# A change to a kernel

A Trainium2 kernel in raw Bass. Each change is traced through the code before it is run; then its result is given, and at the end why.

## The inputs

From the reference program:

~~~python
kernel_name = 'mk_early_fusion_embed_d4_tok_img768_r4_b00562'
~~~

The reference program's inputs, by name, type and shape:

~~~text
x: float32 [16, 3, 84, 84]
x_txt: int32 [16, 77]
L0_tok_conv_w: float32 [192, 3, 16, 16]
L0_tok_conv_b: float32 [192]
L0_tok_pos_table: float32 [1024, 192]
L0_txt_token_embeddings: float32 [50257, 192]
L0_attn_position_embeds: float32 [511, 192]
L0_attn_Wq: float32 [4, 48, 192]
L0_attn_Wk: float32 [4, 48, 192]
L0_attn_bk: float32 [768]
L0_attn_Wv: float32 [4, 48, 48]
L0_attn_bv: float32 [192]
L0_attn_r_kernel: float32 [192, 12, 64]
L0_attn_r_w_bias: float32 [12, 64]
L0_attn_r_r_bias: float32 [12, 64]
L0_attn_Wo: float32 [192, 192]
L0_attn_bo: float32 [192]
L0_attn_gamma: float32 [192]
L0_attn_beta: float32 [192]
L0_ffn_slots: float32 [64, 192]
L0_ffn_scale: float32 [64]
L0_ffn_fc1_weight: float32 [64, 192, 768]
L0_ffn_fc1_bias: float32 [64, 768]
L0_ffn_fc2_weight: float32 [64, 768, 192]
L0_ffn_fc2_bias: float32 [64, 192]
L0_ffn_norm_weight: float32 [192]
L1_attn_ln1_g: float32 [192]
L1_attn_ln1_b: float32 [192]
L1_attn_in_proj_w: float32 [192, 768]
L1_attn_conv_w: float32 [384, 4]
L1_attn_conv_b: float32 [384]
L1_attn_out_proj_w: float32 [384, 192]
L1_attn_ln2_g: float32 [192]
L1_attn_ln2_b: float32 [192]
L1_attn_qkv_w: float32 [192, 576]
L1_attn_qkv_b: float32 [576]
L1_attn_attn_proj_w: float32 [192, 192]
L1_attn_attn_proj_b: float32 [192]
L1_attn_ln3_g: float32 [192]
L1_attn_ln3_b: float32 [192]
L1_attn_ffn1_w: float32 [192, 768]
L1_attn_ffn1_b: float32 [768]
L1_attn_ffn2_w: float32 [768, 192]
L1_attn_ffn2_b: float32 [192]
L1_ffn_router_w: float32 [8, 192]
L1_ffn_w1: float32 [8, 512, 192]
L1_ffn_w2: float32 [8, 192, 512]
L2_attn_w_q: float32 [192, 768]
L2_attn_w_k: float32 [192, 768]
L2_attn_w_v: float32 [192, 768]
L2_attn_w_o: float32 [768, 192]
L2_attn_b_o: float32 [192]
L2_ffn_in_weight: float32 [768, 192]
L2_ffn_in_bias: float32 [768]
L2_ffn_out_weight: float32 [768, 192]
L3_attn_W_qkv: float32 [192, 576]
L3_attn_b_qkv: float32 [576]
L3_ffn_router_w: float32 [8, 192]
L3_ffn_w1: float32 [8, 192, 768]
L3_ffn_b1: float32 [8, 768]
L3_ffn_w2: float32 [8, 768, 192]
L3_ffn_b2: float32 [8, 192]
~~~

## The kernel

This version passes the check below. Parts that the changes do not touch are left out, as marked.

~~~python
from contextlib import ExitStack, contextmanager
import numpy as np
import concourse.bass as bass
from concourse import mybir
F32 = mybir.dt.float32
I32 = mybir.dt.int32
ACT = mybir.ActivationFunctionType
ALU = mybir.AluOpType
AX = mybir.AxisListType
NB = 16
T = 102
NPATCH = 25
D = 192
KD = 96
GB = 4
NG = NB // GB
TG = GB * T
HEADS = 12
HPU = 3
UPB = HEADS // HPU
TU = HPU * T
FF = 768
FT = FF // 128
NSLOT = 64
NE = 8
I1 = 512
INNER = 384
CT3 = INNER // 128
KCONV = 4
RING = 4
NREL = 2 * T - 1
VOCAB = 50257
KP = 768
EPS = 1e-5
POS_PAIRS = ((0, 1), (3, 4), (2, 6), (5, 9), (7, 8), (10, 11))
MARKS = tuple(range(8))
# ... lines 37 to 39 left out
SBANKS, TBANKS, OBANKS, XBANKS, FBANKS = (0, 1), (2, 3), (4, 5), (6, 7), (2, 3, 6, 7)
class Count:
    def __init__(self, who, notes):
        self.who, self.notes = who, notes
        self.total, self.turn, self.per = {}, {}, {}
        self.i = None
        self.loops = 0
        self.turns_of_banks = {}
    def now(self, name):
        n = self.total.get(name, 0) + self.turn.get(name, 0)
        per = self.per.get(name, 0)
        return n + self.i * per if self.i is not None and per else n
    def one(self, name, by=1):
        self.turn[name] = self.turn.get(name, 0) + by
        return by
    def take(self, name, by=1):
        self.one(name, by)
        return self.now(name)
    def bank(self, banks):
        n = self.turns_of_banks.get(banks, 0)
        self.turns_of_banks[banks] = n + 1
        return banks[n % len(banks)]
    def first_banks(self):
        self.turns_of_banks = {}
    def _settle(self, times):
        for name, n in self.turn.items():
            self.total[name] = self.total.get(name, 0) + n * times
        self.turn, self.per, self.turns_of_banks = {}, {}, {}
        self.i = None
    @contextmanager
    def loop(self, engine, times):
        self._settle(1)
        key = (self.who, self.loops)
        self.loops += 1
        self.per = dict(self.notes.get(key, {}))
        with engine.Fori(0, times) as i:
            self.i = i
            yield i
            self.notes[key] = dict(self.turn)
        self._settle(times)
def build(nc, t, out, scratch, flat, notes):
    ctx = ExitStack()
    with ctx:
        def sb(name, shape, dt=F32):
            return ctx.enter_context(nc.sbuf_tensor(name, shape, dt))
        sem = {}
        def signal(*names):
            for name in names:
                sem[name] = ctx.enter_context(nc.semaphore(name))
        H = sb("H", [T, NB, D])
        XN = sb("XN", [T, GB, D])
        X1 = sb("X1", [T, GB, D])
        XT = sb("XT", [KD, 2, TG])
        QT = sb("QT", [128, 6, TG])
        KT = sb("KT", [128, 6, TG])
        PB = [sb(f"PB{j}", [T, 4, T]) for j in range(2)]
        PT = [sb(f"PT{j}", [T, 4, T]) for j in range(2)]
        V = sb("V", [T, GB * HEADS * 65])
        ON = [sb(f"ON{j}", [T, FF]) for j in range(2)]
        OT = [sb(f"OT{j}", [128, 6, T]) for j in range(2)]
        HT = sb("HT", [128, FT, TG])
        W1B = [sb(f"W1_{r}", [KD + 1, 2, FF]) for r in range(RING)]
        W1 = [w[0:KD] for w in W1B]
        W2 = [sb(f"W2_{r}", [128, FT, D]) for r in range(RING)]
        SLOTS = sb("SLOTS", [128, 2 * 2 * NSLOT * NB + NB * T])
        YT = SLOTS[0:KD, 0:2048].rearrange("p (k s b) -> p k s b", k=2, s=NSLOT)
        Y2T = SLOTS[0:KD, 2048:4096].rearrange("p (k s b) -> p k s b", k=2, s=NSLOT)
        XA = SLOTS[0:T, 0:NB * D].rearrange("p (b d) -> p b d", b=NB)
        CT = SLOTS[0:NSLOT, 4096:4096 + NB * T].rearrange("p (b t) -> p b t", b=NB)
        per_slot = lambda buf: buf[:].rearrange("p h t -> p (h t)")[:, 0:GB * NSLOT].rearrange(
            "p (b s) -> p b s", b=GB)
        LG4, CW, DW = per_slot(PT[0]), per_slot(PB[1]), per_slot(PT[1])
        DP = PB[0][0:NSLOT, :, :]
        Y2 = [ON[j][0:NSLOT, 0:D] for j in range(2)]
        flat_of = lambda buf, parts, c0, c1: buf[0:parts].rearrange("p k t -> p (k t)")[:, c0:c1]
        XS = flat_of(KT, KD + 1, 0, 2 * 128).rearrange("p (k s b) -> p k s b", k=2, s=RING)
        HR = flat_of(QT, 128, 0, FF)
        YR = flat_of(QT, 128, FF, FF + D)
        HS = HT[:, :, 0:128]
        SL, SL2 = ON[0][0:NSLOT, D:2 * D], ON[1][0:NSLOT, D:2 * D]
        ident = sb("ident", [128, 128])
        ones = sb("ones", [128, 128])
        marked = sb("marked", [1, 8])
        amarked = sb("amarked", [1, 8])
        expo = sb("expo", [128, 2, GB])
        ST = sb("ST", [T, GB, 6])
        MV = sb("MV", [T, GB, 2])
        VE = sb("VE", [T, GB])
        RS = sb("RS", [T, GB])
        MX = sb("MX", [T, GB])
        SM = sb("SM", [T, GB])
        RC = sb("RC", [T, GB])
        TS = sb("TS", [T, GB])
        IDS = sb("IDS", [T, NB], I32)
        LG = sb("LG", [T, NB, NE])
        E1 = [QT[0:T, j, 0:NB * NE].rearrange("p (b e) -> p b e", b=NB) for j in range(6)]
        E2 = [sb(f"E2_{j}", [T, NB]) for j in range(3)]
        RUN = sb("RUN", [T, NE])
        ORDER = sb("ORDER", [T, NB, NE])
        WT8 = KT[0:NE, 0:4, :].rearrange("p k (b t) -> p (k b) t", b=4)
        AREA = sb("AREA", [128, 13620])
        def area():
            at = [0]
            def piece(parts, *shape):
                n = int(np.prod(shape))
                ap = AREA[0:parts, at[0]:at[0] + n]
                at[0] += n
                assert at[0] <= 13620
                if len(shape) == 2:
                    ap = ap.rearrange("p (a b) -> p a b", a=shape[0])
                elif len(shape) == 3:
                    ap = ap.rearrange("p (a b c) -> p a b c", a=shape[0], b=shape[1])
                return ap
            return piece
# ... lines 154 to 159 left out
        QR = a0(128, 6, TG)
        PR = a0(T, HEADS, NREL)
        POS = [a0(T, HEADS, T) for _ in range(2)]
# ... lines 163 to 170 left out
        XALL = a1(KD, 2, NB * T)
# ... lines 172 to 187 left out
        rt3, bb1, bb2 = a2(KD, 2, NE), a2(128, NE, FT), a2(NE, D)
        psum = [ctx.enter_context(nc.psum_tensor(f"bank{k}", [128, 512], F32)) for k in range(8)]
# ... lines 190 to 193 left out
        signal("patches_loaded", "ids_loaded", "words_loaded", "w0_loaded", "w1_loaded", "w2_loaded",
# ... lines 195 to 199 left out
               "xn_ready", "xn_taken",
               "xt_ready",
               "xt_copied",
               "scores_ready",
               "probs_in", "probs_ready",
               "exp_ready",
               "pr_ready", "pr_stored", "pos_loaded0", "pos_loaded1", "pos_used",
               "conv_ready", "gate_ready", "gated",
               "slot_in", "yt_ready", "slot_rows",
               "attn0_done", "attn1_done",
               "router_ready", "out_ready", "out_stored")
        block = ctx.enter_context(nc.Block())
        def head(buf, h, per_tile, dk, cols):
            unit, j = h // HPU, h % HPU
            p = (unit % per_tile) * (128 // per_tile)
            return buf[p:p + dk, (unit // per_tile) * HPU + j, cols]
        def cols(bb):
            return slice(bb * T, (bb + 1) * T)
        UNITS = GB * UPB
        STEPS = UNITS + 4
        def last_of(step):
            return step // UPB if 0 <= step < UNITS and step % UPB == UPB - 1 else None
        @block.sync
        def _(sp):
            at = Count("sp", notes)
            def load(dst, src, name):
                sp.dma_start(dst, src).then_inc(sem[name], at.one(name, 16))
# ... lines 227 to 245 left out
            for dst, name in ((SL, "slots"), (slS, "slot_scale"), (nw0, "norm_weight"), (fb2, "fc2_bias"), (rt1, "router1")):
                load(dst if name == "slots" else dst[:], t[name], "slots_loaded")
            def fill_w1(r, w1, rounds=1):
                sp.wait_ge(sem[f"w1_used{r}"], at.now(f"w1_used{r}"))
                at.one(f"w1_used{r}", rounds)
                sp.dma_start(W1B[r][0:w1.shape[0], :, 0:w1.shape[2]], w1).then_inc(sem[f"w1_loaded{r}"], 16)
            def fill_w2(r, w2):
                sp.wait_ge(sem[f"w2_used{r}"], at.now(f"w2_used{r}"))
                at.one(f"w2_used{r}")
                sp.dma_start(W2[r][:, 0:w2.shape[1], :], w2).then_inc(sem[f"w2_loaded{r}"], 16)
            def fill(r, w1, w2):
                fill_w1(r, w1, NG)
                fill_w2(r, w2)
            def fill_slots(first):
                for r in range(RING):
                    fill_w1(r, t["fc1"][bass.ds(first + r, 1)].rearrange("o p k f -> (o p) k f"))
                for r in range(RING):
                    fill_w2(r, t["fc2"][bass.ds(first + r, 1)].rearrange("o p k f -> (o p) k f"))
            fill_slots(0)
            with at.loop(sp, NG) as g:
                for bb in range(GB):
                    here = scratch[bass.ds(g * GB + bb, 1)].rearrange("o t n -> (o t) n")
                    sp.wait_ge(sem["pr_ready"], at.take("pr_ready"))
                    sp.dma_start(here, PR.rearrange("p h n -> p (h n)")
                                 ).then_inc(sem["pr_stored"], at.one("pr_stored", 16))
                    sp.wait_ge(sem["pr_stored"], at.now("pr_stored"))
                    if bb < 2:
                        sp.wait_ge(sem["pos_used"], at.now("pos_used"))
                    else:
                        sp.wait_ge(sem["pos_used"], at.take("pos_used"))
# ... lines 276 to 281 left out
            def load_area(pieces, name):
                for dst, src, p in pieces:
                    load(dst, t[src].rearrange("(k p) n -> p k n", p=p) if p else t[src], name)
# ... lines 285 to 297 left out
                    sp.wait_ge(sem["attn1_done"], 1)
# ... lines 299 to 311 left out
        def _(pool):
            at = Count("pool", notes)
            def step(ins):
                ins.then_inc(sem["pool_step"], at.one("pool_step"))
                pool.wait_ge(sem["pool_step"], at.now("pool_step"))
# ... lines 317 to 336 left out
            def power(half, rows=T, width=GB):
                pool.wait_ge(sem["power_in"], at.take("power_in"))
                pool.tensor_tensor(RS[0:rows, 0:width], VE[0:rows, 0:width], expo[0:rows, half, 0:width],
                                   ALU.pow).then_inc(sem["power_out"], at.one("power_out"))
            power(1, NSLOT, 1)
            def powers(n):
                for _ in range(n):
                    power(0)
# ... lines 345 to 357 left out
            with at.loop(pool, NSLOT // RING) as j:
                for r in range(RING):
                    pool.wait_ge(sem[f"w1_used{r}"], at.now(f"w1_used{r}"))
                    at.one(f"w1_used{r}")
                pool.tensor_copy(XS[0:KD, :, :, 0:NB], YT[:, :, bass.ds(j * RING, RING), :]
                                 ).then_inc(sem["slot_rows"], at.one("slot_rows"))
            step(pool.memset(wqk1, 0.0))
            pool.wait_ge(sem["w1_loaded"], 16 * W1_LOADS)
            for k in range(2):
                for q in range(2):
# ... lines 368 to 371 left out
            def gate():
                for c in range(CT3):
                    pool.wait_ge(sem["gate_ready"], at.take("gate_ready"))
                    pool.tensor_tensor(QT[:, c, :], HT[:, c, :], HT[:, 3 + c, :], ALU.mult
                                       ).then_inc(sem["gated"], at.one("gated"))
            powers(2)
            with at.loop(pool, NG - 1):
                powers(2)
                gate()
            powers(1)
            gate()
            with at.loop(pool, 2 * NG - 1):
                powers(1)
            def router_copies():
                def copy(g):
                    pool.wait_ge(sem["xt_ready"], at.take("xt_ready"))
                    pool.tensor_copy(XALL[:, :, bass.ds(g * TG, TG)], XT[:]
                                     ).then_inc(sem["xt_copied"], at.one("xt_copied"))
                powers(1)
                with at.loop(pool, NG - 1) as g:
                    powers(1)
                    copy(g)
                copy(NG - 1)
            router_copies()
            pool.memset(V[:], 1.0).then_inc(sem["constants_ready"], 1)
            with at.loop(pool, 3 * NG):
                powers(1)
            router_copies()
        @block.vector
        def _(dve):
            at = Count("dve", notes)
            at.one("yt_ready")
            tt, ts, stt = dve.tensor_tensor, dve.tensor_scalar, dve.scalar_tensor_tensor
            def step(ins):
                ins.then_inc(sem["vector_step"], at.one("vector_step"))
                dve.wait_ge(sem["vector_step"], at.now("vector_step"))
            def give(ins, name):
                ins.then_inc(sem[name], at.one(name))
            def full(k):
                dve.wait_ge(sem[f"bank_full{k}"], at.take(f"bank_full{k}"))
                return psum[k]
            def mark(name):
                n = at.bank(MARKS)
                give(dve.memset(marked[:, n:n + 1], 0.0), name)
            def free(ins, k):
                ins.then_inc(sem[f"bank_free{k}"], at.one(f"bank_free{k}"))
                dve.wait_ge(sem[f"bank_free{k}"], at.now(f"bank_free{k}"))
            def power(ins):
                give(ins, "power_in")
                dve.wait_ge(sem["power_out"], at.take("power_out"))
            def wide(ap, n):
                return ap.unsqueeze(2).to_broadcast([ap.shape[0], ap.shape[1], n])
            def layernorm(src, dst, eps=EPS, name=None):
# ... lines 425 to 433 left out
                if name:
                    dve.wait_ge(sem["xn_taken"], at.now(name))
                for bb in range(GB):
                    last = ts(dst(bb), src(bb), MV[:, bb, 0:1], RS[:, bb:bb + 1], ALU.subtract, ALU.mult)
                if name:
                    give(last, name)
                    dve.wait_ge(sem[name], at.now(name))
                else:
                    step(last)
            xn = lambda bb: XN[:, bb, :]
            x1 = lambda bb: X1[:, bb, :]
            def group(buf, g):
                return buf[:, bass.ds(g * GB, GB), :]
            def spread(v):
                return v.unsqueeze(1).to_broadcast([T, GB, D])
            def in_turns(prepare, consume, then):
                with at.loop(dve, NG - 1) as g:
                    prepare(g + 1)
                    consume(g)
                then()
                consume(NG - 1)
                at.first_banks()
            def a_of(g):
                return lambda bb: XA[:, bass.ds(g * GB + bb, 1), :].rearrange("p o d -> p (o d)")
            def h_of(g):
                return lambda bb: H[:, bass.ds(g * GB + bb, 1), :].rearrange("p o d -> p (o d)")
# ... lines 460 to 478 left out
            def norm_unit(n, dv):
                bb, unit = n // UPB, n % UPB
                k = at.bank(OBANKS)
                o = full(k)[0:T, 0:HPU * (dv + 1)].rearrange("p (h d) -> p h d", h=HPU)
                step(dve.reciprocal(RC[:, 0:HPU], o[:, :, dv]))
                on = ON[bb % 2][:, 0:HEADS * dv].rearrange("p (h d) -> p h d", d=dv)
                free(tt(on[:, HPU * unit:HPU * unit + HPU, :], o[:, :, 0:dv], wide(RC[:, 0:HPU], dv), ALU.mult), k)
            def attention(dv, pos, finish):
                for s in range(STEPS):
                    if s < UNITS:
                        softmax_unit(s, pos)
                    if 0 <= s - 2 < UNITS:
                        norm_unit(s - 2, dv)
                    if last_of(s - 4) is not None:
                        bb = last_of(s - 4)
                        k = at.bank(OBANKS)
                        finish(bb, full(k)[0:T, 0:D], k)
# ... lines 496 to 509 left out
            def pairs(consume):
                for first in range(0, GB, 2):
                    k = at.bank(OBANKS)
                    o = full(k)
                    last = None
                    for bb in (first, first + 1):
                        last = consume(bb, o[0:T, (bb - first) * D:(bb - first + 1) * D])
                    free(last, k)
# ... lines 518 to 538 left out
            def prepare_a0(g):
                layernorm(h_of(g), xn, name="xn_ready")
                step(tt(group(XA, g), XN[:], spread(bo0), ALU.add))
            def attend_0(g):
                values(V, 16, bv0)
                attention(16, True, lambda bb, o, k: free(tt(a_of(g)(bb), o, a_of(g)(bb), ALU.add), k))
                layernorm(a_of(g), a_of(g), eps=1e-9)
                step(tt(group(XA, g), group(XA, g), spread(gamma0), ALU.mult))
                step(tt(group(XA, g), group(XA, g), spread(beta0), ALU.add))
                step(tt(group(H, g), group(H, g), group(XA, g), ALU.add))
# ... lines 549 to 611 left out
            def prepare_c1(g):
                layernorm(h_of(g), a_of(g))
                layernorm(a_of(g), xn, name="xn_ready")
# ... lines 615 to 627 left out
            def prepare_a1(g):
                layernorm(a_of(g), xn, name="xn_ready")
                step(tt(group(XA, g), group(XA, g), spread(bp1), ALU.add))
            def attend_1(g):
                values(V, 16, bv1)
                attention(16, False, lambda bb, o, k: free(tt(a_of(g)(bb), a_of(g)(bb), o, ALU.add), k))
            def prepare_f1(g):
                layernorm(a_of(g), xn, name="xn_ready")
                step(tt(group(XA, g), group(XA, g), spread(bf2), ALU.add))
            def mlp_1(g):
                pairs(lambda bb, o: tt(a_of(g)(bb), a_of(g)(bb), o, ALU.add))
                step(tt(group(H, g), group(H, g), group(XA, g), ALU.add))
            def prepare_h(g):
                layernorm(h_of(g), xn, name="xn_ready")
# ... lines 642 to 646 left out
            def logits(g):
                k = at.bank(OBANKS)
                o = full(k)[0:T, 0:GB * NE].rearrange("p (b e) -> p b e", b=GB)
                free(dve.tensor_copy(LG[:, bass.ds(g * GB, GB), :], o), k)
            def probabilities():
                step(dve.tensor_reduce(E2[0][:], LG[:], AX.X, ALU.max))
                give(tt(E1[0], LG[:], wide(E2[0][:], NE), ALU.subtract), "probs_in")
                dve.wait_ge(sem["exp_ready"], at.take("exp_ready"))
                step(dve.tensor_reduce(E2[0][:], E1[0], AX.X, ALU.add))
                step(dve.reciprocal(E2[1][:], E2[0][:]))
                step(tt(E1[0], E1[0], wide(E2[1][:], NE), ALU.mult))
            def best_two():
                step(dve.tensor_copy(E1[2], E1[0]))
                for n in range(2):
                    step(dve.tensor_reduce(E2[0][:], E1[2], AX.X, ALU.max))
                    step(tt(E1[3], E1[2], wide(E2[0][:], NE), ALU.is_equal))
                    step(tt(E1[3], E1[3], ORDER[:], ALU.mult))
                    step(dve.tensor_reduce(E2[1][:], E1[3], AX.X, ALU.max))
                    step(tt(E1[4 + n], ORDER[:], wide(E2[1][:], NE), ALU.is_equal))
                    if n == 0:
                        step(stt(E1[2], E1[4], -2.0, E1[2], ALU.mult, ALU.add))
                step(tt(E1[4], E1[4], E1[5], ALU.add))
                step(tt(E1[1], E1[0], E1[4], ALU.mult))
            def share():
                step(dve.tensor_reduce(E2[0][:], E1[1], AX.X, ALU.add))
                step(dve.reciprocal(E2[1][:], E2[0][:]))
                step(tt(E1[1], E1[1], wide(E2[1][:], NE), ALU.mult))
            def experts():
                for e in range(NE):
                    with at.loop(dve, NG) as g:
                        for bb0 in range(0, GB, 2):
                            k = at.bank(OBANKS)
                            o = full(k)
                            for j in range(2):
                                w = E1[1][:, bass.ds(g * GB + bb0 + j, 1), e]
                                hh = h_of(g)(bb0 + j)
                                last = stt(hh, o[0:T, j * D:(j + 1) * D], w, hh, ALU.mult, ALU.add)
                            free(last, k)
                    mark(f"w2_used{e % RING}")
            in_turns(prepare_h, logits, lambda: None)
            probabilities()
            mark("router_ready")
            best_two()
            k = at.bank(OBANKS)
            o = full(k)[0:T, 0:NB * NE].rearrange("p (b e) -> p e b", e=NE)
            free(dve.tensor_reduce(RUN[:], o, AX.X, ALU.add), k)
            step(ts(RUN[:], RUN[:], -1.0, 1.0 - 0.9, ALU.add, ALU.mult))
            step(ts(RUN[:], RUN[:], 1.0, 0.01, ALU.add, ALU.add))
            step(dve.reciprocal(RUN[:], RUN[:]))
            step(tt(E1[1], E1[1], RUN[:].unsqueeze(1).to_broadcast([T, NB, NE]), ALU.mult))
            share()
            experts()
            dve.wait_ge(sem["w2_loaded"], 16 * W2_LOADS)
            dve.wait_ge(sem["constants_ready"], 2)
            def prepare_a2(g):
                layernorm(h_of(g), xn, name="xn_ready")
                step(tt(group(H, g), group(H, g), spread(bo2), ALU.add))
            def attend_2(g):
                values(V, 64, None)
                attention(64, False, lambda bb, o, k: free(tt(h_of(g)(bb), h_of(g)(bb), o, ALU.add), k))
            def mlp_2(g):
                pairs(lambda bb, o: tt(h_of(g)(bb), h_of(g)(bb), o, ALU.add))
# ... lines 709 to 725 left out
            in_turns(prepare_h, logits, lambda: None)
            probabilities()
            best_two()
            share()
            mark("router_ready")
            for first in range(0, NB, 2):
                k = at.bank(OBANKS)
                o = full(k)[0:T, 0:2 * D].rearrange("p (b d) -> p b d", b=2)
                free(tt(H[:, first:first + 2, :], H[:, first:first + 2, :], o, ALU.add), k)
            experts()
            for _ in range(NG):
                mark("out_ready")
        @block.scalar
        def _(act):
            at = Count("act", notes)
            activation = act.activation
            def give(ins, name):
                ins.then_inc(sem[name], at.one(name))
            def full(k):
                act.wait_ge(sem[f"bank_full{k}"], at.take(f"bank_full{k}"))
                return psum[k]
            def free(ins, k):
                give(ins, f"bank_free{k}")
            def mark(name):
                n = at.bank(MARKS)
                give(activation(amarked[:, n:n + 1], ident[0:1, 0:1], ACT.Copy), name)
            def turned(dst, scale=None, bias=None):
                for part in range(2):
                    k = at.bank(XBANKS)
                    src = full(k)[0:KD, 0:TG]
                    if scale is None:
                        free(activation(dst[:, part, :], src, ACT.Copy), k)
                    else:
                        free(activation(dst[:, part, :], src, ACT.Identity, scale=scale[:, part:part + 1],
                                        bias=bias[:, part:part + 1]), k)
            def hidden(tiles, func, bias, src_ready=None):
                for m in range(tiles):
                    k = at.bank(FBANKS)
                    src = full(k)[:, 0:TG]
                    free(activation(HT[:, m, :], src, func, bias=0.0 if bias is None else bias(m)), k)
            def exponentials(buf, scale=1.0, name="probs_ready"):
                act.wait_ge(sem["probs_in"], at.take("probs_in"))
                give(activation(buf, buf, ACT.Exp, scale=scale), name)
            def attention(dv, scale, pos=None):
                for s in range(STEPS):
                    if s < UNITS:
                        exponentials(PB[s % 2][:, 0:HPU, :], scale)
                    if 0 <= s - 1 < UNITS:
                        k = at.bank(TBANKS)
                        src = full(k)[0:T, 0:TU].rearrange("p (h t) -> p h t", h=HPU)
# ... lines 776 to 787 left out
            act.sem_inc(sem["yt_ready"], 1)
            act.wait_ge(sem["constants_ready"], 1)
            k = at.bank(XBANKS)
            src = full(k)[0:KD, 0:2 * NSLOT].rearrange("p (k s) -> p k s", k=2)
            free(activation(slT[:], src, ACT.Copy), k)
            act.wait_ge(sem["w0_loaded"], W0_LOADS)
            for p in range(6):
                k = at.bank(TBANKS)
                free(activation(RT[:, p, :], full(k)[:, 0:NREL], ACT.Copy), k)
            with at.loop(act, NG) as g:
# ... lines 798 to 806 left out
                def pos_rows():
                    act.wait_ge(sem["pr_stored"], at.now("pr_ready") * 16 + 16)
                    for h0, h1 in POS_PAIRS:
                        k = at.bank(XBANKS)
                        src = full(k)[0:T, 0:2 * NREL].rearrange("p (h n) -> p h n", h=2)
                        free(activation(PR[:, h0:h1 + 1:h1 - h0, 0:NREL], src, ACT.Copy), k)
                    mark("pr_ready")
# ... lines 814 to 835 left out
            for b in range(NB):
                k = at.bank(XBANKS)
                free(activation(Y2[b % 2], full(k)[0:NSLOT, 0:D], ACT.Copy), k)
            act.wait_ge(sem["w1_loaded"], 16 * W1_LOADS)
            act.wait_ge(sem["padded"], 1)
            with at.loop(act, NG) as g:
                turned(XT, g1[:, 0, :], b1[:, 0, :])
                for c in range(CT3):
                    k = at.bank(TBANKS)
                    free(activation(HT[:, 3 + c, :], full(k)[:, 0:TG], ACT.Silu), k)
                    act.wait_ge(sem["conv_ready"], at.take("conv_ready"))
                    give(activation(HT[:, c, :], HT[:, c, :], ACT.Silu), "gate_ready")
            with at.loop(act, NG) as g:
                turned(XT, g1[:, 1, :], b1[:, 1, :])
                for dst in range(6):
                    k = at.bank(XBANKS)
                    free(activation((QT, KT)[dst // 3][:, dst % 3, :], full(k)[:, 0:TG], ACT.Identity,
                                    bias=bqk1[:, dst:dst + 1]), k)
                attention(16, 0.25)
            with at.loop(act, NG) as g:
                turned(XT, g1[:, 2, :], b1[:, 2, :])
                hidden(FT, ACT.Gelu, lambda m: bf1[:, m:m + 1])
            def router_inputs():
                with at.loop(act, NG) as g:
                    turned(XT)
                    mark("xt_ready")
            router_inputs()
            exponentials(E1[0], name="exp_ready")
            for e in range(NE):
                with at.loop(act, NG) as g:
                    hidden(I1 // 128, ACT.Silu, None)
            act.wait_ge(sem["w2_loaded"], 16 * W2_LOADS)
            with at.loop(act, NG) as g:
                turned(XT)
                for buf in (QT, KT):
                    for p in range(6):
                        k = at.bank(XBANKS)
                        free(activation(buf[:, p, :], full(k)[:, 0:TG], ACT.Copy), k)
                attention(64, 0.125)
            with at.loop(act, NG) as g:
# ... lines 876 to 882 left out
                                    bias=bqk3[:, dst:dst + 1]), k)
            router_inputs()
            exponentials(E1[0], name="exp_ready")
            for first in range(0, NB, 4):
                k = at.bank(TBANKS)
                src = full(k)[0:NE, 0:TG].rearrange("p (b t) -> p b t", b=4)
                free(activation(WT8[:, first:first + 4, :], src, ACT.Copy), k)
            for e in range(NE):
                with at.loop(act, NG) as g:
                    hidden(FT, ACT.Gelu, lambda m: bb1[:, e, m:m + 1])
        @block.tensor
        def _(pe):
            at = Count("pe", notes)
            def claim(banks):
                k = at.bank(banks)
                pe.wait_ge(sem[f"bank_free{k}"], at.now(f"bank_full{k}") + 1)
                return k, psum[k]
            def filled(ins, k):
                ins.then_inc(sem[f"bank_full{k}"], at.one(f"bank_full{k}"))
                return k, at.now(f"bank_full{k}")
            def moved(*fillings):
                for k, n in fillings:
                    pe.wait_ge(sem[f"bank_free{k}"], n + 1)
            def product(dst, pieces):
                for n, (lhsT, rhs) in enumerate(pieces):
                    last = pe.matmul(dst, lhsT, rhs, start=n == 0, stop=n == len(pieces) - 1)
                    if n == 0 and len(pieces) > 1:
                        say_taken(last)
                return last
            fresh = []
            def say_taken(ins):
                if fresh:
                    fresh.clear()
                    ins.then_inc(sem["xn_taken"], 1)
            def turn_group(src):
                out = []
                for part in range(2):
                    k, p = claim(XBANKS)
                    for bb in range(GB):
                        last = pe.transpose(p[0:KD, cols(bb)], src[:, bb, part * KD:(part + 1) * KD],
                                            ident[0:T, 0:T])
                    out.append(filled(last, k))
                return out
            def xt():
                pe.wait_ge(sem["xn_ready"], at.take("xn_ready"))
                moved(*turn_group(XN))
                fresh.append(True)
            def two(w, n0, n1, x=XT):
                return [(w[:, part, n0:n1], x[:, part, :]) for part in range(2)]
            def token_rows(x, bb, w, n0=0, n1=D):
                return [(x[:, part, cols(bb)], w[:, part, n0:n1]) for part in range(w.shape[1])]
            def pairs(pieces):
                out = []
                for first in range(0, GB, 2):
                    k, p = claim(OBANKS)
                    for bb in (first, first + 1):
                        last = product(p[0:T, (bb - first) * D:(bb - first + 1) * D], pieces(bb))
                    out.append(filled(last, k))
                return out
            def mlp(tiles, w1, x, w2, w1_used=None):
                tokens = []
                for m in range(tiles):
                    k, p = claim(FBANKS)
                    last = product(p[:, 0:TG], [(w1[:, part, m * 128:(m + 1) * 128], x(part)) for part in range(2)])
                    tokens.append(filled(last, k))
                for first in range(0, GB, 2):
                    k, p = claim(OBANKS)
                    for bb in (first, first + 1):
                        for m in range(tiles):
                            if bb == 0:
                                moved(tokens[m])
                            last = pe.matmul(p[0:T, (bb - first) * D:(bb - first + 1) * D], HT[:, m, cols(bb)],
                                             w2[:, m, 0:D], start=m == 0, stop=m == tiles - 1)
                            if bb == 0 and m == 0 and w1_used:
                                last.then_inc(sem[w1_used], at.one(w1_used))
                    filled(last, k)
            def attention(dk, per_tile, dv, wo, pos=None):
# ... lines 960 to 1049 left out
                def pos(bb):
                    for pair in POS_PAIRS:
                        k, p = claim(XBANKS)
                        for j, h in enumerate(pair):
                            last = pe.matmul(p[0:T, j * NREL:(j + 1) * NREL], head(QR, h, 2, 64, cols(bb)),
                                             head(RT, h, 2, 64, slice(0, NREL)), start=True, stop=True)
                        filled(last, k)
# ... lines 1057 to 1093 left out
            def slots_product(o, n, piece, used=None):
                for m in range(n):
                    for r in range(RING):
                        last = pe.matmul(o[32 * r:32 * r + 32, :], *piece(r, m), start=m == 0, stop=m == n - 1)
                        if used and m == n - 1 and r < RING - 1:
                            last.then_inc(sem[f"{used}{r}"], at.one(f"{used}{r}"))
                return last
            with at.loop(pe, NSLOT // RING) as j:
# ... lines 1102 to 1112 left out
                for half in range(2):
                    k, p = claim(SBANKS)
                    for f in range(3):
                        last = pe.transpose(p[:, f * 128:(f + 1) * 128],
                                            HR[:, (3 * half + f) * 128:(3 * half + f + 1) * 128], ident[:])
                        if f < RING // 2:
                            last.then_inc(sem[f"w1_used{2 * half + f}"], at.one(f"w1_used{2 * half + f}"))
                    turned.append(filled(last, k))
                for r in range(RING):
                    pe.wait_ge(sem[f"w2_loaded{r}"], at.take(f"w2_loaded{r}", 16))
                moved(*turned)
                k, p = claim(OBANKS)
# ... lines 1125 to 1127 left out
                for part in range(2):
                    last = pe.transpose(p[0:KD, part * 128:(part + 1) * 128], YR[:, part * KD:(part + 1) * KD],
                                        ident[:])
                    if part == 0:
                        last.then_inc(sem[f"w2_used{RING - 1}"], at.one(f"w2_used{RING - 1}"))
                y_moved = filled(last, k)
            pe.wait_ge(sem[f"bank_free{y_moved[0]}"], at.now(f"bank_full{y_moved[0]}") + 1)
            y2 = {}
            for s in range(NB + 1):
# ... lines 1137 to 1142 left out
                if s >= 1:
# ... lines 1144 to 1150 left out
                    if b % 2:
                        filled(last, kk)
            pe.wait_ge(sem["w1_loaded"], 16 * W1_LOADS)
            pe.wait_ge(sem["padded"], 1)
            with at.loop(pe, NG) as g:
# ... lines 1156 to 1174 left out
                mlp(FT, wf1, lambda part: XT[:, part, :], wf2)
            def router_inputs(w):
                with at.loop(pe, NG) as g:
                    xt()
                    k, p = claim(OBANKS)
                    for bb in range(GB):
                        last = product(p[0:T, bb * NE:(bb + 1) * NE], token_rows(XT, bb, w, 0, NE))
                    filled(last, k)
                    pe.wait_ge(sem["xt_copied"], at.take("xt_copied"))
            def experts(tiles):
                for e in range(NE):
                    r = e % RING
                    pe.wait_ge(sem[f"w1_loaded{r}"], at.take(f"w1_loaded{r}", 16))
                    pe.wait_ge(sem[f"w2_loaded{r}"], at.take(f"w2_loaded{r}", 16))
                    with at.loop(pe, NG) as g:
                        mlp(tiles, W1[r], lambda part: XALL[:, part, bass.ds(g * TG, TG)], W2[r], f"w1_used{r}")
            router_inputs(rt1)
            pe.wait_ge(sem["router_ready"], at.take("router_ready"))
            k, p = claim(OBANKS)
            filled(pe.matmul(p[0:T, 0:NB * NE], ones[0:T, 0:T], E1[0].rearrange("p b e -> p (b e)"),
                             start=True, stop=True), k)
            experts(I1 // 128)
            pe.wait_ge(sem["w2_loaded"], 16 * W2_LOADS)
            with at.loop(pe, NG) as g:
                xt()
# ... lines 1200 to 1298 left out
def program(nc, shapes, notes):
    t = {name: nc.dram_tensor(f"in_{name}", shape, dt, kind="ExternalInput").ap()
         for name, (shape, dt) in shapes.items()}
    out = nc.dram_tensor("out_h", (T, NB, D), F32, kind="ExternalOutput").ap()
    row = HEADS * NREL
    scratch = nc.dram_tensor("pos_scratch", (NB, T, row), F32, kind="Internal").ap()
    flat = scratch.rearrange("b t n -> (b t n)")
    build(nc, t, out, scratch, flat, notes)
def kernel(**inputs):
    import concourse.bacc as _bacc
    from concourse.bass_utils import run_bass_kernel_spmd as _run
    t = laid_out(inputs)
    shapes = {k: (v.shape, mybir.dt.from_np(v.dtype)) for k, v in t.items()}
    notes = {}
    program(_bacc.Bacc("TRN2", target_bir_lowering=False, num_devices=1), shapes, notes)
    nc = _bacc.Bacc("TRN2", target_bir_lowering=False, num_devices=1)
    program(nc, shapes, notes)
    r = _run(nc, [{f"in_{k}": v for k, v in t.items()}], core_ids=[0])
    return np.ascontiguousarray(r.results[0]["out_h"].transpose(1, 0, 2))
~~~

## The check

Each version is built for the chip and then run in the instruction-level simulator with its race detector on. The run must end, and the outputs must be finite and agree with the reference within bounds. A version can fail by a data race, a semaphore race, a deadlock, NaN or inf, wrong values, a read of memory that it has not written, or a refusal by the build. The simulator fills memory that was never written with NaN and refuses most reads of bytes that still belong to an earlier tile.

## Change 1, to the kernel above

~~~diff
--- before.py
+++ after.py
@@ -3,6 +3,7 @@
 import concourse.bass as bass
 from concourse import mybir
 F32 = mybir.dt.float32
+F32R = mybir.dt.float32r
 I32 = mybir.dt.int32
 ACT = mybir.ActivationFunctionType
 ALU = mybir.AluOpType
@@ -86,22 +87,28 @@
         def signal(*names):
             for name in names:
                 sem[name] = ctx.enter_context(nc.semaphore(name))
+        shapes = {"KT": [128, 6, TG],
+                  "V": [T, GB * HEADS * 65],
+                  "HT": [128, FT, TG],
+                  **{f"W1_{r}": [KD + 1, 2, FF] for r in range(RING)},
+                  **{f"W2_{r}": [128, FT, D] for r in range(RING)},
+                  "SLOTS": [128, 2 * 2 * NSLOT * NB + NB * T],
+                  "AREA": [128, 13620]}
+        with ExitStack() as first:
+            whole = {name: first.enter_context(nc.sbuf_tensor(name, shape, F32)) for name, shape in shapes.items()}
+        rounded = {name: sb(f"{name}_R", shape, F32R) for name, shape in shapes.items()}
+        KT, V, HT, SLOTS, AREA = (whole[n] for n in ("KT", "V", "HT", "SLOTS", "AREA"))
+        W1B, W2 = ([whole[f"W{n}_{r}"] for r in range(RING)] for n in (1, 2))
         H = sb("H", [T, NB, D])
         XN = sb("XN", [T, GB, D])
         X1 = sb("X1", [T, GB, D])
         XT = sb("XT", [KD, 2, TG])
         QT = sb("QT", [128, 6, TG])
-        KT = sb("KT", [128, 6, TG])
         PB = [sb(f"PB{j}", [T, 4, T]) for j in range(2)]
         PT = [sb(f"PT{j}", [T, 4, T]) for j in range(2)]
-        V = sb("V", [T, GB * HEADS * 65])
         ON = [sb(f"ON{j}", [T, FF]) for j in range(2)]
         OT = [sb(f"OT{j}", [128, 6, T]) for j in range(2)]
-        HT = sb("HT", [128, FT, TG])
-        W1B = [sb(f"W1_{r}", [KD + 1, 2, FF]) for r in range(RING)]
         W1 = [w[0:KD] for w in W1B]
-        W2 = [sb(f"W2_{r}", [128, FT, D]) for r in range(RING)]
-        SLOTS = sb("SLOTS", [128, 2 * 2 * NSLOT * NB + NB * T])
         YT = SLOTS[0:KD, 0:2048].rearrange("p (k s b) -> p k s b", k=2, s=NSLOT)
         Y2T = SLOTS[0:KD, 2048:4096].rearrange("p (k s b) -> p k s b", k=2, s=NSLOT)
         XA = SLOTS[0:T, 0:NB * D].rearrange("p (b d) -> p b d", b=NB)
@@ -116,6 +123,19 @@
         HR = flat_of(QT, 128, 0, FF)
         YR = flat_of(QT, 128, FF, FF + D)
         HS = HT[:, :, 0:128]
+        def twice(name, view):
+            return view(whole[name]), view(rounded[name])
+        by_k = lambda ap: ap.rearrange("p (k t) -> p k t", k=2)
+        XALL_H, XALL_HR = twice("SLOTS", lambda b: by_k(b[0:KD, 0:2 * NB * T]))
+        XALL_LR = by_k(rounded["AREA"][0:KD, 0:2 * NB * T])
+        HT_H, HT_HR = twice("KT", lambda b: b)
+        HT_LR = rounded["HT"]
+        W1_H, W1_HR = zip(*[twice("V", lambda b: by_k(b[0:KD, j * 2 * FF:(j + 1) * 2 * FF])) for j in range(2)])
+        W1_LR = [rounded[f"W1_{r}"][0:KD] for r in range(RING)]
+        after = 2 * NB * T
+        W2_H, W2_HR = zip(*[twice("SLOTS", lambda b: b[:, after + j * FT * D:after + (j + 1) * FT * D].rearrange(
+            "p (f d) -> p f d", f=FT)) for j in range(2)])
+        W2_LR = [rounded[f"W2_{r}"] for r in range(RING)]
         SL, SL2 = ON[0][0:NSLOT, D:2 * D], ON[1][0:NSLOT, D:2 * D]
         ident = sb("ident", [128, 128])
         ones = sb("ones", [128, 128])
@@ -137,7 +157,6 @@
         RUN = sb("RUN", [T, NE])
         ORDER = sb("ORDER", [T, NB, NE])
         WT8 = KT[0:NE, 0:4, :].rearrange("p k (b t) -> p (k b) t", b=4)
-        AREA = sb("AREA", [128, 13620])
         def area():
             at = [0]
             def piece(parts, *shape):
@@ -206,6 +225,8 @@
                "pr_ready", "pr_stored", "pos_loaded0", "pos_loaded1", "pos_used",
                "conv_ready", "gate_ready", "gated",
                "slot_in", "yt_ready", "slot_rows",
+               "w1_split", "w2_split",
+               "hidden_ready", "hidden_split",
                "attn0_done", "attn1_done",
                "router_ready", "out_ready", "out_stored")
         block = ctx.enter_context(nc.Block())
@@ -385,18 +406,43 @@
             def router_copies():
                 def copy(g):
                     pool.wait_ge(sem["xt_ready"], at.take("xt_ready"))
-                    pool.tensor_copy(XALL[:, :, bass.ds(g * TG, TG)], XT[:]
-                                     ).then_inc(sem["xt_copied"], at.one("xt_copied"))
+                    here = (slice(None), slice(None), bass.ds(g * TG, TG))
+                    pool.tensor_tensor(XALL_LR[here], XT[:], XALL_H[here], ALU.subtract
+                                       ).then_inc(sem["xt_copied"], at.one("xt_copied"))
                 powers(1)
                 with at.loop(pool, NG - 1) as g:
                     powers(1)
                     copy(g)
                 copy(NG - 1)
+            def split_weights(w1_cols, tiles):
+                def used(e):
+                    pool.wait_ge(sem[f"w1_used{e % RING}"], at.take(f"w1_used{e % RING}", NG))
+                    pool.wait_ge(sem[f"w2_used{e % RING}"], at.take(f"w2_used{e % RING}"))
+                for e in range(NE):
+                    r = e % RING
+                    if e >= 2:
+                        used(e - 2)
+                    c, f = (slice(None), slice(None), slice(0, w1_cols)), (slice(None), slice(0, tiles))
+                    for src, high, high_r, low_r, name in (
+                            (W1[r][c], W1_H[e % 2][c], W1_HR[e % 2][c], W1_LR[r][c], "w1"),
+                            (W2[r][f], W2_H[e % 2][f], W2_HR[e % 2][f], W2_LR[r][f], "w2")):
+                        pool.wait_ge(sem[f"{name}_loaded{r}"], at.take(f"{name}_loaded{r}", 16))
+                        step(pool.tensor_copy(high_r, src))
+                        pool.tensor_tensor(low_r, src, high, ALU.subtract
+                                           ).then_inc(sem[f"{name}_split"], at.one(f"{name}_split"))
+                used(NE - 2)
+                used(NE - 1)
+            for r in range(RING):
+                for name in ("w1_loaded", "w2_loaded"):
+                    at.one(f"{name}{r}", 16 * (NSLOT // RING))
+                at.one(f"w2_used{r}", NSLOT // RING)
             router_copies()
+            split_weights(I1, I1 // 128)
             pool.memset(V[:], 1.0).then_inc(sem["constants_ready"], 1)
             with at.loop(pool, 3 * NG):
                 powers(1)
             router_copies()
+            split_weights(FF, FT)
         @block.vector
         def _(dve):
             at = Count("dve", notes)
@@ -671,9 +717,12 @@
                 step(dve.tensor_reduce(E2[0][:], E1[1], AX.X, ALU.add))
                 step(dve.reciprocal(E2[1][:], E2[0][:]))
                 step(tt(E1[1], E1[1], wide(E2[1][:], NE), ALU.mult))
-            def experts():
+            def experts(tiles):
                 for e in range(NE):
                     with at.loop(dve, NG) as g:
+                        for m in range(tiles):
+                            dve.wait_ge(sem["hidden_ready"], at.take("hidden_ready"))
+                            give(tt(HT_LR[:, m, :], HT[:, m, :], HT_H[:, m, :], ALU.subtract), "hidden_split")
                         for bb0 in range(0, GB, 2):
                             k = at.bank(OBANKS)
                             o = full(k)
@@ -695,7 +744,7 @@
             step(dve.reciprocal(RUN[:], RUN[:]))
             step(tt(E1[1], E1[1], RUN[:].unsqueeze(1).to_broadcast([T, NB, NE]), ALU.mult))
             share()
-            experts()
+            experts(I1 // 128)
             dve.wait_ge(sem["w2_loaded"], 16 * W2_LOADS)
             dve.wait_ge(sem["constants_ready"], 2)
             def prepare_a2(g):
@@ -732,7 +781,7 @@
                 k = at.bank(OBANKS)
                 o = full(k)[0:T, 0:2 * D].rearrange("p (b d) -> p b d", b=2)
                 free(tt(H[:, first:first + 2, :], H[:, first:first + 2, :], o, ALU.add), k)
-            experts()
+            experts(FT)
             for _ in range(NG):
                 mark("out_ready")
         @block.scalar
@@ -763,6 +812,18 @@
                     k = at.bank(FBANKS)
                     src = full(k)[:, 0:TG]
                     free(activation(HT[:, m, :], src, func, bias=0.0 if bias is None else bias(m)), k)
+            def hidden_parts(tiles, func, bias):
+                def high(m, k, n):
+                    act.wait_ge(sem[f"bank_free{k}"], n)
+                    give(activation(HT_HR[:, m, :], HT[:, m, :], ACT.Copy), "hidden_ready")
+                last = None
+                for m in range(tiles):
+                    k = at.bank(FBANKS)
+                    free(activation(HT[:, m, :], full(k)[:, 0:TG], func, bias=0.0 if bias is None else bias(m)), k)
+                    if last:
+                        high(*last)
+                    last = m, k, at.now(f"bank_free{k}")
+                high(*last)
             def exponentials(buf, scale=1.0, name="probs_ready"):
                 act.wait_ge(sem["probs_in"], at.take("probs_in"))
                 give(activation(buf, buf, ACT.Exp, scale=scale), name)
@@ -857,13 +918,18 @@
                 hidden(FT, ACT.Gelu, lambda m: bf1[:, m:m + 1])
             def router_inputs():
                 with at.loop(act, NG) as g:
-                    turned(XT)
+                    for part in range(2):
+                        k = at.bank(XBANKS)
+                        src = full(k)[0:KD, 0:TG]
+                        activation(XT[:, part, :], src, ACT.Copy)
+                        free(activation(XALL_HR[:, part, bass.ds(g * TG, TG)], src, ACT.Copy), k)
                     mark("xt_ready")
+            act.wait_ge(sem["attn1_done"], 1)
             router_inputs()
             exponentials(E1[0], name="exp_ready")
             for e in range(NE):
                 with at.loop(act, NG) as g:
-                    hidden(I1 // 128, ACT.Silu, None)
+                    hidden_parts(I1 // 128, ACT.Silu, None)
             act.wait_ge(sem["w2_loaded"], 16 * W2_LOADS)
             with at.loop(act, NG) as g:
                 turned(XT)
@@ -889,7 +955,7 @@
                 free(activation(WT8[:, first:first + 4, :], src, ACT.Copy), k)
             for e in range(NE):
                 with at.loop(act, NG) as g:
-                    hidden(FT, ACT.Gelu, lambda m: bb1[:, e, m:m + 1])
+                    hidden_parts(FT, ACT.Gelu, lambda m: bb1[:, e, m:m + 1])
         @block.tensor
         def _(pe):
             at = Count("pe", notes)
@@ -1181,13 +1247,38 @@
                         last = product(p[0:T, bb * NE:(bb + 1) * NE], token_rows(XT, bb, w, 0, NE))
                     filled(last, k)
                     pe.wait_ge(sem["xt_copied"], at.take("xt_copied"))
+            def by_parts(stationary, moving):
+                (s_high, s_low), (m_high, m_low) = stationary, moving
+                return [(s_high, m_high), (s_high, m_low), (s_low, m_high)]
             def experts(tiles):
                 for e in range(NE):
                     r = e % RING
-                    pe.wait_ge(sem[f"w1_loaded{r}"], at.take(f"w1_loaded{r}", 16))
-                    pe.wait_ge(sem[f"w2_loaded{r}"], at.take(f"w2_loaded{r}", 16))
+                    pe.wait_ge(sem["w1_split"], at.take("w1_split"))
+                    pe.wait_ge(sem["w2_split"], at.take("w2_split"))
                     with at.loop(pe, NG) as g:
-                        mlp(tiles, W1[r], lambda part: XALL[:, part, bass.ds(g * TG, TG)], W2[r], f"w1_used{r}")
+                        for m in range(tiles):
+                            k, p = claim(FBANKS)
+                            c = slice(m * 128, (m + 1) * 128)
+                            pieces = []
+                            for part in range(2):
+                                pieces += by_parts([w[:, part, c] for w in (W1_HR[e % 2], W1_LR[r])],
+                                                   [x[:, part, bass.ds(g * TG, TG)] for x in (XALL_HR, XALL_LR)])
+                            filled(product(p[:, 0:TG], pieces), k)
+                        for first in range(0, GB, 2):
+                            k, p = claim(OBANKS)
+                            for bb in (first, first + 1):
+                                o = p[0:T, (bb - first) * D:(bb - first + 1) * D]
+                                for m in range(tiles):
+                                    if bb == 0:
+                                        pe.wait_ge(sem["hidden_split"], at.take("hidden_split"))
+                                    for n, (lhsT, rhs) in enumerate(by_parts(
+                                            [h[:, m, cols(bb)] for h in (HT_HR, HT_LR)],
+                                            [w[:, m, :] for w in (W2_HR[e % 2], W2_LR[r])])):
+                                        last = pe.matmul(o, lhsT, rhs, start=m == 0 and n == 0,
+                                                         stop=m == tiles - 1 and n == 2)
+                                        if bb == 0 and m == 0 and n == 0:
+                                            last.then_inc(sem[f"w1_used{r}"], at.one(f"w1_used{r}"))
+                            filled(last, k)
             router_inputs(rt1)
             pe.wait_ge(sem["router_ready"], at.take("router_ready"))
             k, p = claim(OBANKS)
~~~

### Trace

1. Hunks in order.
 - `F32R` is defined.
 - KT, V, HT, W1_r, W2_r, SLOTS and AREA are allocated as F32, released, and allocated again as F32R.
 - Views: XALL_H/HR and W2_H/HR on SLOTS, XALL_LR on AREA, HT_H/HR on KT, HT_LR on HT, W1_H/HR on V, W1_LR/W2_LR on the ring.
 - Semaphores w1_split, w2_split, hidden_ready, hidden_split.
 - Pool: `copy` becomes a subtraction; `split_weights` follows each `router_copies`.
 - Vector: `experts(tiles)` subtracts each hidden tile.
 - Scalar: `hidden_parts`, a second write in `router_inputs`, a wait on attn1_done.
 - Tensor: three products per old product.

2. Do the two sets of names cover the same bytes? `with ExitStack() as first:` is the first allocation in `build`, and it closes before `rounded` is made from the same dict, same order, same 4-byte sizes. A stack allocation returns to the same base, so each pair coincides and peak space does not grow. The old tensors were the same seven kinds.

3. Bounds. SLOTS has 4096+1632 = 5728 columns. XALL takes 0:3264; W2_H takes 3264+2*1152 = 5568. V has 4*12*65 = 3120 columns on 102 partitions; W1_H needs 2*1536 = 3072 on 96. HT_H is [128, 6, 408] on KT, equal. XALL_LR is columns 0:3264 of AREA, within 13620.

4. Operand legality. All pool operands (XT, SLOTS, AREA, V, ring) are SBUF. Every F32R matmul operand is written under its F32R name: XALL_HR by Scalar, XALL_LR by Pool, W*_HR and W*_LR by Pool, HT_HR by Scalar, HT_LR by Vector. Both sides of each product are F32R. Widths are 408 and 192 moving, 128 and 102 stationary, output F32 in one bank. Nothing here exceeds 512 columns.

5. Router inputs. Scalar writes XT with no increment, then `free(activation(XALL_HR...` on the same bank. ScalarE is strict FIFO per the Trainium skill ("PSUM — Partial Sum Buffer"), but that alone concerns queue order. The passing code relies on `mark("xt_ready")` completing after the XT activations, with Pool reading XT on that signal alone. The new XT write sits under the same rule, now also for PE through bank_free. Pool then reads XT and XALL_H after xt_ready; PE waits xt_copied before the next `xt()`, so XT is not overwritten early.

6. Does XALL_HR overwrite live XA (SLOTS 0:3072)? In the first router phase Vector's `in_turns` for `mlp_1` presumably runs prepare_h(0) through `then`, followed by mlp_1(3); that call is left out. For g=0 Scalar writes columns 0:408 and 1632:2040. mlp_1(3) reads group 3, columns 2304:3072: no overlap. Groups 0 and 2 were finished before prepare_h(0). For g=1 the writes 408:816 and 2040:2448 do meet group 3, but they need bank_full from XN of prepare_h(1), which Vector makes after mlp_1(3). The attn1_done wait adds a further edge. Its increment is in an omitted line; the sync block already waits for value 1. Whether it precedes router work cannot be read here, though the name places it with block 1.

7. XALL_LR on AREA 0:3264: the old XALL was `a1(KD, 2, NB * T)`, with lines 163 to 170 omitted before it. Its offset, and whether a2 keeps the same range clear, cannot be read. A first piece gives exactly 0:3264. No printed line contradicts it.

8. Pool counts. w1_used{r}: the slot loop takes 16; `take(..., NG)` for e=0 gives 20. PE adds 16 in the slot loop and one per g at `bb == 0 and m == 0 and n == 0`, four per expert: 20. w2_used{r}: 16 plus one, Vector's `mark` per expert: 17. w1_loaded{r}: 16*16 = 256, then 272 for e=0, as PE waited before. For e=4, used(2) has been taken, the ring loads reach 288, w1_used0 was taken at used(0). After the loop used(6) and used(7) close the first phase at 24 for each ring slot. The second phase ends at 32.

9. Weight buffers. e=0 writes W1_HR[0] over V. The last copy(3) waited for xt_ready of g=3, which follows PE's attention reads of V. e=2 reuses half 0 after used(0), whose w1_used fires on a matmul behind all W1 products of the fourth g; matmuls complete in program order. W2_HR waits for w2_used, behind Vector's bank_full of the last group. `step(pool.tensor_copy(high_r, src))` orders the read of `high`. The low write in place over `src` uses identical patterns. SP's refill of W1[r] still waits for w1_used, which PE reaches only after w1_split.

10. Does delaying `pool.memset(V[:], 1.0)` deadlock? It comes after used(7). Vector asks for no power between prepare_h and its wait constants_ready 2, as `in_turns(prepare_h, logits, lambda: None)` has an empty `then`. used(7) depends only on Tensor's w1_used3 and Vector's mark, both before that wait. The cycle does not exist, and the memset no longer meets W1_H reads.

11. Hidden tiles, I1: m = 0..3 in banks 2, 3, 6, 7. Scalar: act(0), act(1), high(0), act(2), high(1), act(3), high(2), high(3). Vector waits hidden_ready 1..4, writes HT_LR in place, increments hidden_split; PE waits 1..4 in the bb=0 pass. At g=1 counts are 5..8. Act(0) of g=1 needs bank_full after PE's product of g=1, behind all HT reads of g=0. With FT=6 the banks are 2, 3, 6, 7, 2, 3; PE's fifth claim needs act(0)'s free only, so no cycle. Totals 128+192 = 320 match on three engines.

12. Is `act.wait_ge(sem[f"bank_free{k}"], n)` strong enough? PE waits `at.now(bank_full) + 1`, so one initial increment exists per bank. n is a true completion only if Scalar's count includes it. The printed Vector `free` waits on its own at.now in the same way and needs the same inclusion for its banks. For Scalar's banks the initial lines are omitted (776 to 787 end just before its sem_inc of yt_ready). If uncounted, the high copy would race with the write of HT. This stays open.

13. KT in the second phase: WT8 is there, read by PE before the experts. high(0) comes after bank_full of the first expert tile, which follows those matmuls on PE. Closed. E1 is in QT, untouched. attend_3 is omitted, so any late XA use there stays unseen.

14. Accumulation. W1 product: six pieces, start at the first, stop at the last. W2: start at m=0, n=0, stop at the last m, n=2. Two column halves of one bank run one after the other, so the start of the second clears only bits of a finished group. Values: high*high + high*low + low*high drops only low*low, so accuracy stays near fp32.

15. Weighing. No printed line gives a fault. The riskiest access is Scalar's HT_HR copy, which reads HT just written; `act.wait_ge(sem[f"bank_free{k}"], n)` closes it if the initial count is held by Scalar. Next are the AREA offset and the place of attn1_done. The forecast is a pass, with a data race as the main alternative.

Verdict before the run: it passes the check (chance of passing: 69 in 100).

### Result

The version read memory that it had not written, or went out of bounds.

~~~text
RuntimeError: Attempt to read data for sbuf tensor SLOTS (id: 17) accessed memory that's potentially conflicting with
  - SLOTS_R (line 85, 
~~~

## Trying a fix

The message refuses a read through `SLOTS` (id 17) because the bytes may conflict with `SLOTS_R`, whose line 85 is printed; the text is cut there. Both names cover the same bytes. In `router_inputs` Scalar writes `XALL_HR`, a view of `SLOTS_R`. After `xt_ready`, Pool's changed `copy` subtracts `XALL_H[here]`, a view of the released `SLOTS`. That is likely the refused read; the cut message names no instruction. Waits order the bytes, but they belong to the other tensor. The slip recurs with `high` in `split_weights`, for W1 over `V` and W2 over `SLOTS`, and with `HT_H` over `KT` on Vector. A repair must read each rounded part under the name that wrote it. Changing the three subtraction inputs does so and keeps the F32R writes and in-place low parts.

~~~diff
--- before.py
+++ after.py
@@ -408,5 +408,5 @@
                     pool.wait_ge(sem["xt_ready"], at.take("xt_ready"))
                     here = (slice(None), slice(None), bass.ds(g * TG, TG))
-                    pool.tensor_tensor(XALL_LR[here], XT[:], XALL_H[here], ALU.subtract
+                    pool.tensor_tensor(XALL_LR[here], XT[:], XALL_HR[here], ALU.subtract
                                        ).then_inc(sem["xt_copied"], at.one("xt_copied"))
                 powers(1)
@@ -429,5 +429,5 @@
                         pool.wait_ge(sem[f"{name}_loaded{r}"], at.take(f"{name}_loaded{r}", 16))
                         step(pool.tensor_copy(high_r, src))
-                        pool.tensor_tensor(low_r, src, high, ALU.subtract
+                        pool.tensor_tensor(low_r, src, high_r, ALU.subtract
                                            ).then_inc(sem[f"{name}_split"], at.one(f"{name}_split"))
                 used(NE - 2)
@@ -723,5 +723,5 @@
                         for m in range(tiles):
                             dve.wait_ge(sem["hidden_ready"], at.take("hidden_ready"))
-                            give(tt(HT_LR[:, m, :], HT[:, m, :], HT_H[:, m, :], ALU.subtract), "hidden_split")
+                            give(tt(HT_LR[:, m, :], HT[:, m, :], HT_HR[:, m, :], ALU.subtract), "hidden_split")
                         for bb0 in range(0, GB, 2):
                             k = at.bank(OBANKS)
~~~

Each subtraction now reads its rounded part under the F32R name that wrote it, while `XT`, `HT` and the ring sources are read under their F32 names before the low write takes their bytes. No count or space total moves. The new risk is a build refusal of an F32R input to `tensor_tensor`. The `bank_free` count in `hidden_parts` and the start of `XALL_LR` in `AREA` rest on left-out lines and may hide a second fault. A pass is more likely than not. Chance of passing: 66 in 100.

The patched version failed with a data race.

~~~text
RaceCondition: Single-core race (core 0)
READ(HT) without proper synchronization with prior op WRITE(HT) which is Activation instruction #689, but this READ is only synchronized with Activation instructions through #688.
Prior Instruction I-6792 : ACT Activation wait:S[bank_full2]>=R[Activation_tmp_6789] out=[dt.float32@HT_set:[[2448, 128], [1, 408]]] in=[dt.float32@bank2_set:[[512, 128], [1, 408]], 0, 1, 0] func=ActivationFunctionType.Silu  update:S[bank_free2]++1
Current Instruction I-6798 : ACT Activation wait:S[bank_free2]>=R[Activation_tmp_6789] out=[dt.float32r@KT_R_set:[[2448, 128], [1, 408]]] in=[dt.float32@HT_set:[[2448, 128], [1, 408]], 0, 1, 0] func=ActivationFunctionType.Copy  update:S[hidden_ready]++1
~~~

### A second try, on top of the first

The first fault is gone: the `SLOTS` refusal no longer appears, and the run reaches the experts, where a fault it had hidden shows. Step 12 left this one open. Activation #689 (I-6792) writes `HT` with Silu and raises `bank_free2`. Copy I-6798 reads `HT`, yet is synchronized only through #688. Both waits name `R[Activation_tmp_6789]`: `bank_full2` for the write, `bank_free2` for the copy. Tensor's `claim` asks for `bank_full` plus one, so `bank_free` stands one above the fillings once a bank is freed. `last = m, k, at.now(f"bank_free{k}")` leaves that one out, and the wait passes before the write completes. The repair needs the fillings taken so far plus one, the value `moved` uses; this line supplies `n` for every call of `high`, in both expert phases.

~~~diff
--- before.py
+++ after.py
@@ -823,5 +823,5 @@
                     if last:
                         high(*last)
-                    last = m, k, at.now(f"bank_free{k}")
+                    last = m, k, at.now(f"bank_full{k}") + 1
                 high(*last)
             def exponentials(buf, scale=1.0, name="probs_ready"):
~~~

Scalar's `full(k)` has just counted the filling, so its number plus one is reached only when the new `HT` write has freed the bank. Tensor cannot refill that bank earlier, and Scalar issues the freeing activation before the copy, so no deadlock follows. `hidden_ready` then carries the order on to Vector. What remains is a hidden fault in the unprinted `AREA` layout or an accuracy bound; a pass is likely. Chance of passing: 82 in 100.

The patched version passed the check.

The pass confirms the three renamed inputs and the raised count together; no run tested the raised count without the renames, and neither was run on a chip. The renames satisfy the checker and move no bytes. The raised count cures a real race, adds no more order than the copy needs, and gives up nothing of the change. In the first try, "before the low write takes their bytes" holds for `HT` and the ring sources only, since the low part of `XT` goes to `AREA`. In the second cause, "the wait passes before the write completes" should read "can pass". The printed lines show no other place to mend.

## Why change 1 failed

The first deciding rule comes from the checker's refusal and the stated check: most reads under one tensor of bytes last written under another are refused. Before the change one name served for both the write and the read: Pool wrote `XALL` and Tensor read it, and neither the ring weights nor `HT` had a second name. For this fault only the checker objects, since address and element size are identical and the wait on `xt_ready` is unchanged. No chip run shows it.

The second rule is that a wait for at least a count protects a read only if that count cannot be reached without the write. `claim` lets Tensor refill a bank when `bank_free` has reached the fillings so far plus one, so at that moment the count already equals the number of the new filling. A wait for that number is met before the activation that reads the bank has finished. Only one more shows that it has. Before the change Scalar never read `HT` back in `hidden`; Tensor did, behind `moved`, which adds the one.

The trace in hindsight. Step 5 had the deciding read in hand, "Pool then reads XT and XALL_H after xt_ready", and tested only its order. Step 2 had shown the two names to be separate tensors on the same bytes. Step 4 checked written names for matmul operands alone ("Every F32R matmul operand is written under its F32R name"), and left out the subtractions. Searching for a writer of `XALL_H`, `W1_H`, `W2_H` or `HT_H` finds none; each is only read.

Step 9 also passed `step(pool.tensor_copy(high_r, src))` as ordering the read of `high`, which is true of time but not of name. Step 15 was then false in "No printed line gives a fault": the subtractions that read `XALL_H[here]`, `high` and `HT_H[:, m, :]` are all printed in the diff.

Step 12 raised the second fault and left it open, and step 15 rightly called it the riskiest access. The step quoted the plus one in `claim`; whether Scalar's own count holds it rests on left-out lines. The message settles it: the waits on `bank_full2` and `bank_free2` name the same register, while a free count that agrees with Tensor's must stand one above the fillings. The first run stopped before it could show this race; the second run showed it, and the patched version waits for one more.

To carry over. When a change lays a second tensor with another dtype over the same bytes, list for every read, elementwise ones included, which tensor name wrote those bytes last, and require the read to use that name; for most reads ordering alone does not satisfy this checker. When an engine waits on its own increments, check that its count includes any increment given at the start.
